# Expert-weight arrival wait moved from the tensor engine to the activation engine in the routed-expert tile loop

A Trainium2 kernel in raw Bass, reviewed for correctness before it was run.

## The reference

~~~python
import numpy as np
import jax
import jax.numpy as jnp
def _softmax(x, axis=-1):
    return jax.nn.softmax(x, axis=axis)
def _gelu(x):
    return jax.nn.gelu(x, approximate=True)
def _silu(x):
    return jax.nn.silu(x)
def _sigmoid(x):
    return jax.nn.sigmoid(x)
def _layernorm(x, axis=-1, eps=1e-05):
    m = jnp.mean(x, axis=axis, keepdims=True)
    v = jnp.var(x, axis=axis, keepdims=True)
    return (x - m) / jnp.sqrt(v + eps)
def _scatter_add(tgt, idx, src, axis=0):
    return tgt.at[idx].add(src)
def _segment_sum(src, seg, n):
    return jax.ops.segment_sum(src, seg, n)
kernel_name = 'mk_xattn_ffn_d2_seqx_r4_2a03cb'
def setup_inputs(seed: int=0):
    np.random.seed(seed)
    _w = jnp.asarray
    def _rec_inputs():
        import jax
        import jax.numpy as jnp
        _rk = jax.random.key(seed)
        x = -0.000929 + 1 * jax.random.normal(jax.random.fold_in(_rk, 1), (4, 512, 512), jnp.float32)
        _lenS = 512 - jax.random.randint(jax.random.fold_in(_rk, 7), (4,), 0, max(1, 512 // 4) + 1, jnp.int32)
        _lenS2 = 1024 - jax.random.randint(jax.random.fold_in(_rk, 8), (4,), 0, max(1, 1024 // 4) + 1, jnp.int32)
        _ctx_2048P = jax.random.normal(jax.random.fold_in(_rk, 11), (4, 16, 512), jnp.float32)
        _ctx_2048c = jax.random.dirichlet(jax.random.fold_in(_rk, 511), 0.3 * jnp.ones((16,), jnp.float32), (4, 1024))
        _ctx_2048t = jnp.einsum('bsk,bkd->bsd', _ctx_2048c, _ctx_2048P)
        _ctx_2048t = _ctx_2048t * jax.lax.rsqrt(jnp.mean(jnp.square(_ctx_2048t)) + 1e-12) * 0.953939
        ctx_2048 = 2.81802e-05 + 1.00001 * (_ctx_2048t + 0.3 * jax.random.normal(jax.random.fold_in(_rk, 611), (4, 1024, 512), jnp.float32))
        _validS = jnp.arange(512)[None, :] < _lenS[:, None]
        _validS2 = jnp.arange(1024)[None, :] < _lenS2[:, None]
        _causal = jnp.tril(jnp.ones((512, 512), dtype=bool))
        mask_BxS2_bk0 = jnp.logical_not(jnp.broadcast_to(_validS2[:, :], (4, 1024)))
        return (x, ctx_2048, mask_BxS2_bk0)
    x, ctx_2048, mask_BxS2_bk0 = _rec_inputs()
    def _L0_xattn_setup():
        import jax, jax.numpy as jnp
        import numpy as np
        from jax import lax
        LN_EPS = 1e-05
        key = jax.random.key(seed)
        ks = jax.random.split(key, 8)
        B, S, T, D = (4, 128, 512, 512)
        scale = 0.02
        return {'Z': jax.random.normal(ks[0], (B, S, D), dtype=jnp.float32), 'kv': jax.random.normal(ks[1], (B, T, D), dtype=jnp.float32), 'decay': jnp.float32(0.9), 'W_in': jax.random.normal(ks[2], (D, D), dtype=jnp.float32) * scale, 'b_in': jnp.zeros((D,), dtype=jnp.float32), 'W_out': jax.random.normal(ks[3], (D, D), dtype=jnp.float32) * scale, 'b_out': jnp.zeros((D,), dtype=jnp.float32), 'gamma': jnp.ones((D,), dtype=jnp.float32), 'beta': jnp.zeros((D,), dtype=jnp.float32)}
    _L0_xattn_all = _L0_xattn_setup()
    _L0_xattn_in = {k: v for k, v in _L0_xattn_all.items() if k in ('decay', 'W_in', 'b_in', 'W_out', 'b_out', 'gamma', 'beta')}
    del _L0_xattn_all
    def _L0_ffn_setup():
        import jax, jax.numpy as jnp
        import numpy as np
        HIDDEN = 512
        INTER = 2048
        SCALE = 64.0
        def fwht(x):
            orig_shape = x.shape
            n = orig_shape[-1]
            x = x.reshape(-1, n)
            h = 1
            while h < n:
                x = x.reshape(-1, n // (2 * h), 2, h)
                a, b = (x[:, :, 0, :], x[:, :, 1, :])
                x = jnp.stack([a + b, a - b], axis=2).reshape(-1, n)
                h *= 2
            return (x / jnp.sqrt(jnp.asarray(n, x.dtype))).reshape(orig_shape)
        key = jax.random.key(seed)
        ks = jax.random.split(key, 8)
        inp = jax.random.normal(ks[0], (4, 512, HIDDEN), dtype=jnp.float32)
        SU_ug = jnp.where(jax.random.bernoulli(ks[1], 0.5, (HIDDEN,)), 1.0, -1.0).astype(jnp.float32)
        SU_dp = jnp.where(jax.random.bernoulli(ks[2], 0.5, (INTER,)), 1.0, -1.0).astype(jnp.float32)
        Wscale_ug = jax.random.uniform(ks[3], (2 * INTER,), jnp.float32, 0.5, 1.5)
        Wscale_dp = jax.random.uniform(ks[4], (HIDDEN,), jnp.float32, 0.5, 1.5)
        W_up = jax.random.normal(ks[5], (INTER, HIDDEN), dtype=jnp.float32) * 0.02
        W_gate = jax.random.normal(ks[6], (INTER, HIDDEN), dtype=jnp.float32) * 0.02
        W_down = jax.random.normal(ks[7], (HIDDEN, INTER), dtype=jnp.float32) * 0.02
        return {'input': inp, 'SU_ug': SU_ug, 'SU_dp': SU_dp, 'Wscale_ug': Wscale_ug, 'Wscale_dp': Wscale_dp, 'W_up': W_up, 'W_gate': W_gate, 'W_down': W_down}
    _L0_ffn_all = _L0_ffn_setup()
    _L0_ffn_in = {k: v for k, v in _L0_ffn_all.items() if k in ('SU_ug', 'SU_dp', 'Wscale_ug', 'Wscale_dp', 'W_up', 'W_gate', 'W_down')}
    del _L0_ffn_all
    def _L1_xattn_setup():
        import jax, jax.numpy as jnp
        import numpy as np
        key = jax.random.key(seed)
        k1, k2, k3 = jax.random.split(key, 3)
        B, S, D, M = (8, 512, 512, 128)
        hidden_states = jax.random.normal(k1, (B, S, D), dtype=jnp.float32)
        memory_tokens = jax.random.normal(k2, (B, M, D), dtype=jnp.float32)
        memory_mask = jax.random.randint(k3, (B, M), 0, 2).astype(jnp.bool_)
        return {'hidden_states': hidden_states, 'memory_tokens': memory_tokens, 'memory_mask': memory_mask}
    _L1_xattn_all = _L1_xattn_setup()
    _L1_xattn_in = {k: v for k, v in _L1_xattn_all.items() if k in ()}
    del _L1_xattn_all
    def _L1_ffn_setup():
        import jax, jax.numpy as jnp
        import numpy as np
        TOP_K = 8
        NUM_EXPERTS = 32
        key = jax.random.key(seed)
        k1, k2, k3, k4, k5 = jax.random.split(key, 5)
        B, S, D, M, E = (4, 256, 512, 192, NUM_EXPERTS)
        return {'hidden_states': jax.random.normal(k1, (B, S, D), dtype=jnp.float32), 'gate_kernel': jax.random.normal(k2, (D, E), dtype=jnp.float32) * 0.02, 'gate_proj': jax.random.normal(k3, (E, D, M), dtype=jnp.float32) * 0.02, 'up_proj': jax.random.normal(k4, (E, D, M), dtype=jnp.float32) * 0.02, 'down_proj': jax.random.normal(k5, (E, M, D), dtype=jnp.float32) * 0.02}
    _L1_ffn_all = _L1_ffn_setup()
    _L1_ffn_in = {k: v for k, v in _L1_ffn_all.items() if k in ('gate_kernel', 'gate_proj', 'up_proj', 'down_proj')}
    del _L1_ffn_all
    return {'x': x, 'ctx_2048': ctx_2048, 'mask_BxS2_bk0': mask_BxS2_bk0, 'L0_xattn_decay': _L0_xattn_in['decay'], 'L0_xattn_W_in': _L0_xattn_in['W_in'], 'L0_xattn_b_in': _L0_xattn_in['b_in'], 'L0_xattn_W_out': _L0_xattn_in['W_out'], 'L0_xattn_b_out': _L0_xattn_in['b_out'], 'L0_xattn_gamma': _L0_xattn_in['gamma'], 'L0_xattn_beta': _L0_xattn_in['beta'], 'L0_ffn_SU_ug': _L0_ffn_in['SU_ug'], 'L0_ffn_SU_dp': _L0_ffn_in['SU_dp'], 'L0_ffn_Wscale_ug': _L0_ffn_in['Wscale_ug'], 'L0_ffn_Wscale_dp': _L0_ffn_in['Wscale_dp'], 'L0_ffn_W_up': _L0_ffn_in['W_up'], 'L0_ffn_W_gate': _L0_ffn_in['W_gate'], 'L0_ffn_W_down': _L0_ffn_in['W_down'], 'L1_ffn_gate_kernel': _L1_ffn_in['gate_kernel'], 'L1_ffn_gate_proj': _L1_ffn_in['gate_proj'], 'L1_ffn_up_proj': _L1_ffn_in['up_proj'], 'L1_ffn_down_proj': _L1_ffn_in['down_proj']}
def reference(x, ctx_2048, mask_BxS2_bk0, L0_xattn_decay, L0_xattn_W_in, L0_xattn_b_in, L0_xattn_W_out, L0_xattn_b_out, L0_xattn_gamma, L0_xattn_beta, L0_ffn_SU_ug, L0_ffn_SU_dp, L0_ffn_Wscale_ug, L0_ffn_Wscale_dp, L0_ffn_W_up, L0_ffn_W_gate, L0_ffn_W_down, L1_ffn_gate_kernel, L1_ffn_gate_proj, L1_ffn_up_proj, L1_ffn_down_proj):
    import jax
    import jax.numpy as jnp
    def _L0_xattn_ref(Z, kv, decay, W_in, b_in, W_out, b_out, gamma, beta):
        import jax, jax.numpy as jnp
        import numpy as np
        from jax import lax
        LN_EPS = 1e-05
        B, T, D = kv.shape
        K = jax.nn.sigmoid(decay)
        x = jnp.einsum('btd,ed->bte', kv, W_in) + b_in
        def scan_fn(s, xt):
            s = K * s + xt
            return (s, s)
        s0 = jnp.zeros((B, D), dtype=kv.dtype)
        _, states = lax.scan(scan_fn, s0, jnp.swapaxes(x, 0, 1))
        states = jnp.swapaxes(states, 0, 1)
        proj = jnp.einsum('btd,ed->bte', states, W_out) + b_out
        summary = jnp.mean(proj, axis=1, keepdims=True)
        y = Z + summary
        mu = jnp.mean(y, axis=-1, keepdims=True)
        var = jnp.mean((y - mu) ** 2, axis=-1, keepdims=True)
        return (y - mu) / jnp.sqrt(var + LN_EPS) * gamma + beta
    def _L0_ffn_ref(input, SU_ug, SU_dp, Wscale_ug, Wscale_dp, W_up, W_gate, W_down):
        import jax, jax.numpy as jnp
        import numpy as np
        HIDDEN = 512
        INTER = 2048
        SCALE = 64.0
        def fwht(x):
            orig_shape = x.shape
            n = orig_shape[-1]
            x = x.reshape(-1, n)
            h = 1
            while h < n:
                x = x.reshape(-1, n // (2 * h), 2, h)
                a, b = (x[:, :, 0, :], x[:, :, 1, :])
                x = jnp.stack([a + b, a - b], axis=2).reshape(-1, n)
                h *= 2
            return (x / jnp.sqrt(jnp.asarray(n, x.dtype))).reshape(orig_shape)
        n = SU_ug.shape[0]
        x = input.reshape(-1, n)
        x = fwht(x * SU_ug) / SCALE
        x_up = x @ W_up.T * (Wscale_ug[:INTER] * SCALE)
        x_gate = x @ W_gate.T * (Wscale_ug[INTER:] * SCALE)
        x = jax.nn.silu(x_gate) * x_up
        x = fwht(x * SU_dp) / SCALE
        x = x @ W_down.T * (Wscale_dp * SCALE)
        return x.reshape(input.shape)
    def _L1_xattn_ref(hidden_states, memory_tokens, memory_mask):
        import jax, jax.numpy as jnp
        import numpy as np
        B, S, D = hidden_states.shape
        scale = 1.0 / jnp.sqrt(jnp.asarray(D, hidden_states.dtype))
        scores = jnp.einsum('bsd,bmd->bsm', hidden_states, memory_tokens) * scale
        neg_inf = jnp.asarray(-1e+30, scores.dtype)
        scores = jnp.where(memory_mask[:, None, :], scores, neg_inf)
        attn = jax.nn.softmax(scores, axis=-1)
        readout = jnp.einsum('bsm,bmd->bsd', attn, memory_tokens)
        valid_b = jnp.any(memory_mask, axis=-1)
        out = jnp.where(valid_b[:, None, None], readout, jnp.zeros_like(readout))
        return out
    def _L1_ffn_ref(hidden_states, gate_kernel, gate_proj, up_proj, down_proj):
        import jax, jax.numpy as jnp
        import numpy as np
        TOP_K = 8
        NUM_EXPERTS = 32
        B, S, D = hidden_states.shape
        T = B * S
        x2d = hidden_states.reshape(T, D)
        router_logits = x2d @ gate_kernel
        routing_weights = jax.nn.softmax(router_logits, axis=-1)
        routing_weights, selected_experts = jax.lax.top_k(routing_weights, TOP_K)
        routing_weights = routing_weights / jnp.sum(routing_weights, axis=-1, keepdims=True)
        flat_experts = selected_experts.reshape(-1)
        sort_idx = jnp.argsort(flat_experts)
        token_rows = sort_idx // TOP_K
        sorted_inputs = jnp.take(x2d, token_rows, axis=0)
        group_sizes = jnp.bincount(flat_experts, length=NUM_EXPERTS).astype(jnp.int32)
        w0 = jax.lax.ragged_dot(sorted_inputs, gate_proj, group_sizes, preferred_element_type=jnp.float32)
        w1 = jax.lax.ragged_dot(sorted_inputs, up_proj, group_sizes, preferred_element_type=jnp.float32)
        inter = jax.nn.silu(w0) * w1
        expert_out = jax.lax.ragged_dot(inter, down_proj, group_sizes, preferred_element_type=jnp.float32)
        unsorted = jnp.take(expert_out, jnp.argsort(sort_idx), axis=0)
        per_token = unsorted.reshape(T, TOP_K, D)
        output = jnp.einsum('BKE,BK->BE', per_token.astype(jnp.float32), routing_weights.astype(jnp.float32))
        return output.reshape(B, S, D)
    x = x + _L0_xattn_ref(_layernorm(x, axis=-1), ctx_2048, L0_xattn_decay, L0_xattn_W_in, L0_xattn_b_in, L0_xattn_W_out, L0_xattn_b_out, L0_xattn_gamma, L0_xattn_beta)
    x = x + _L0_ffn_ref(_layernorm(x, axis=-1), L0_ffn_SU_ug, L0_ffn_SU_dp, L0_ffn_Wscale_ug, L0_ffn_Wscale_dp, L0_ffn_W_up, L0_ffn_W_gate, L0_ffn_W_down)
    x = x + _L1_xattn_ref(_layernorm(x, axis=-1), ctx_2048, mask_BxS2_bk0)
    x = x + _L1_ffn_ref(_layernorm(x, axis=-1), L1_ffn_gate_kernel, L1_ffn_gate_proj, L1_ffn_up_proj, L1_ffn_down_proj)
    return x
_drawn_inputs = setup_inputs
def setup_inputs(seed=0):
    import zlib
    import numpy as np
    out = dict(_drawn_inputs(seed))
    spreads = {'L0_xattn_b_in': (0.0, 0.1),
     'L0_xattn_b_out': (0.0, 0.1),
     'L0_xattn_gamma': (1.0, 0.2),
     'L0_xattn_beta': (0.0, 0.1)}
    factors = {'L0_ffn_Wscale_dp': 3.801,
     'L1_ffn_gate_kernel': 8.0,
     'L1_ffn_gate_proj': 8.0,
     'L1_ffn_up_proj': 8.0,
     'L1_ffn_down_proj': 8.0}
    for name, (base, spread) in spreads.items():
        noise = np.random.default_rng([zlib.crc32(name.encode()), seed]).standard_normal(out[name].shape)
        drawn = base * np.exp(spread * noise) if base else spread * noise
        out[name] = jnp.asarray(drawn.astype(out[name].dtype))
    for name, factor in factors.items():
        out[name] = (out[name] * factor).astype(out[name].dtype)
    return out
~~~

## The kernel before

This version passed the check below.

Parts that the change does not touch are left out, as marked.

~~~python
from contextlib import ExitStack
import numpy as np
import concourse.bass as bass
from concourse import mybir
F32 = mybir.dt.float32
F16 = mybir.dt.float16
U8 = mybir.dt.uint8
I32 = mybir.dt.int32
ALU = mybir.AluOpType
ACT = mybir.ActivationFunctionType
AXX = mybir.AxisListType.X
P = 128
B, S, D, T2 = 4, 512, 512, 1024
KC = D // P
TT = S // P
NT = B * TT
INTER = 2048
FC = INTER // P
NE, M, TOPK = 32, 192, 8
ML = M - P
GU = 2 * M
EW = KC * GU + 2 * D
EH = EW // 2
EL = KC * GU + D
E16 = EW + EL
NTOK = B * S
NTILE = NTOK * TOPK // P + NE
TABLE = NTILE + 8
LIST = NTOK // P
TW = D + NE
U = 8
AHEAD = U // 2
V = 4
NEWTON = 13
MAGIC = 0x5F3759DF
KEYC = T2 // P
EPS = 1e-5
W_S = 256.0
U_S = 32.0
N_S = 32.0
H_S = 64.0
C_S = 64.0
P_S = 1024.0
E_S = 64.0
C_BIN, C_SUG, C_SDP, C_WU, C_WG, C_DEC = 0, KC, 2 * KC, 2 * KC + FC, 2 * KC + 2 * FC, 2 * KC + 3 * FC
NCOL = C_DEC + 1
Q_ROUND = {0: 4, 1: 5, 2: 6, 3: 8}
R_ROUND = {0: 7, 1: 9, 2: 10, 3: 11}
CHOOSE = (None, 3, 3, 2)
def copied_before(q):
    return KC * (q + min(q, B))
def beside(b, slot, place):
    at = 3 * slot + place
    chunks = []
    if b == 0:
# ... lines 56 to 63 left out
    for when, *what in chunks:
        if when == at:
            return what
    return None, None, None
def wait(eng, sem, value):
    if isinstance(value, int) and value <= 0:
        return
    eng.wait_ge(sem, value)
def wait_apart(eng, sem, value, passed):
    eng.wait_ge(sem, value)
    eng.sem_inc(passed, 1)
def build(nc, a_x, a_ctxT, a_ctx, a_mask, a_winT, a_woutT, a_cols, a_rows, a_wug, a_wdT,
          a_gk, a_exp, a_ident, a_had, a_tri, d_exp, d_list, d_tok, a_out):
    ctx = ExitStack()
    with ctx:
        def sb(name, shape, dt):
            return ctx.enter_context(nc.sbuf_tensor(name, shape, dt))
        def sem(name):
            return ctx.enter_context(nc.semaphore(name))
        X = sb("X", [P, NT * D], F32)
        HT = sb("HT", [P, 8192], F32)
        Z = sb("Z", [P, TT, D], F32)
        SUMM = sb("SUMM", [P, B, D], F32)
        ROWS = sb("ROWS", [P, 4, D], F32)
        COLS = sb("COLS", [P, NCOL], F32)
        BIG = sb("BIG", [P, 24576], F32)
        EX = sb("EX", [P, 3072], F32)
# ... lines 91 to 95 left out
        SG = sb("SG", [P, 2, FC], F32)
# ... lines 97 to 105 left out
        RT = sb("RT", [P, 4, TT, NE], F32)
        G = sb("G", [P, 2, TT, NE], F32)
        SEL = sb("SEL", [P, TT, NE], F16)
        SELS = sb("SELS", [P, NE], F16)
        M8 = sb("M8", [P, TT, 8], F32)
        RS = sb("RS", [P, 2, TT], F32)
        RI = sb("RI", [P, 3, TT * NE], I32)
        RP = sb("RP", [P, TT * NE], F32)
        EOFF = sb("EOFF", [P, TT, NE], F32)
        POS = sb("POS", [P, 2, TT, 8], I32)
        IDS = sb("IDS", [P, NT], I32)
        IDC = sb("IDC", [P, 2, TT], I32)
        TROW = sb("TROW", [P, TABLE], F32)
        first = sb("first", [1, 16], F32)
        PS = ctx.enter_context(nc.psum_tensor("PS", [P, 8, 512], F32))
        def f16(t, start, shape):
            n = int(np.prod(shape)) // 2
            v = t[:, start:start + n].bitcast(F16)
            if len(shape) == 2:
                return v.rearrange("p (a b) -> p a b", a=shape[0])
            return v
        def f32(t, start, shape):
            v = t[:, start:start + int(np.prod(shape))]
            if len(shape) == 2:
                return v.rearrange("p (a b) -> p a b", a=shape[0])
            return v
        cxT = [f32(BIG, i * 4096, (KC, T2)) for i in range(B)]
        winT = f32(BIG, 16384, (KC, D))
# ... lines 134 to 138 left out
        WA = [f32(X, TT * D, (FC, P)), f32(X, 2 * TT * D, (FC, P)), f32(HT, 2048, (FC, P))]
        WB = f32(X, 3 * TT * D, (FC, P))
# ... lines 141 to 148 left out
        def had_hi(b, k):
            return hid[:, bass.ds((b % 2) * (2 * KC * S) + k * S, S)]
        def had_lo(b, k):
            return hid[:, bass.ds((b % 2) * (2 * KC * S) + (KC + k) * S, S)]
        Z16 = Z[:, :, :].bitcast(F16)
        uh = [Z16[:, :, k * 2 * P:k * 2 * P + P] for k in range(KC)]
# ... lines 155 to 195 left out
        def ex(n, dt=F32, p=P):
            v = EX[0:p, o[0]:o[0] + n]
            o[0] += n
            return v if dt is F32 else v.bitcast(dt)
        IDX = ex(NE * LIST + 1, I32)
        TCMP = ex(TABLE // 2, F16)
        CE = ex(1)
        CI = ex(2, I32)
        CH = ex(1, F16)
        TWK = ex(4 * TABLE, p=1).rearrange("p (a t) -> p a t", a=4)
        TAB = ex(5 * TABLE, I32, p=1).rearrange("p (a t) -> p a t", a=5)
        TCUM = ex(NE, I32, p=1)
        GIX = ex(U, I32)
        def xt(tile):
            return X[:, bass.ds(tile * D, D)]
        s_const, s_rows, s_wio, s_x, s_gk, s_mask, s_out = (sem(n) for n in (
            "const_landed", "rows_landed", "mixer_weights_landed", "x_landed", "router_landed", "mask_landed", "out_landed"))
# ... lines 213 to 247 left out
        s_lst, s_zst, s_gst, s_res, s_zr, s_spare, s_idx = (sem(n) for n in (
            "lists_cleared", "tokens_stored", "routing_weights_stored", "residual_stored", "zero_row_ready",
            "spare_rows_cleared", "lists_landed"))
        s_tp, s_tq, s_tab = sem("table_product"), sem("table_step"), sem("tables_ready")
        s_wl = sem("expert_landed")
        s_gi = sem("tile_rows_ready")
        s_xg = [sem(f"tile_gathered{i}") for i in range(U)]
        s_add = [sem(f"tile_added{i}") for i in range(V)]
        s_xt, s_xh, s_xl, s_ug, s_es, s_ea, s_at, s_ah2, s_al2, s_ed, s_y = (sem(n) for n in (
            "tile_transposed", "tile_hi", "tile_lo", "tile_gate_up", "tile_silu", "tile_hidden", "hidden_transposed",
            "hidden_t_hi", "hidden_t_lo", "tile_down", "tile_weighted"))
        block = ctx.enter_context(nc.Block())
        @block.sync
        def _(sp):
# ... lines 262 to 284 left out
            def load_half(e, h):
                src = a_exp[bass.ds(e, 1), :, h * EH:(h + 1) * EH].rearrange("a p w -> p (a w)")
                sp.dma_start(est[h], src).then_inc(s_est[h], 16)
            def store_half(e, h):
                dst = d_exp[bass.ds(e, 1), :, :].rearrange("a p w -> p (a w)")
                nl = (EH, EL - EH)[h]
                sp.dma_start(dst[:, h * EH:(h + 1) * EH], eoh).then_inc(s_eo, 16)
# ... lines 292 to 339 left out
            def load_expert(e, h):
                src = d_exp[bass.ds(e, 1), :, :].rearrange("a p w -> p (a w)")
                sp.dma_start(we[:, h * E16:(h + 1) * E16], src).then_inc(s_wl, 16)
            load_expert(0, 0)
            sp.wait_ge(s_wl, 16)
            load_expert(1, 1)
            sp.wait_ge(s_zr, 1)
# ... lines 347 to 350 left out
            sp.dma_start(IDX[:, 0:NE * LIST], d_list.rearrange("(p c) a -> p (c a)", p=P)).then_inc(s_idx, 16)
            sp.wait_ge(s_tab, 1)
            with sp.Fori(1, NE // 2) as i:
                for h in range(2):
                    wait_apart(sp, s_wl, i * 32 + 16 * h, s_spassed)
                    done = sp.value_load(TCUM[0:1, bass.ds(i * 2 + (h - 2), 1)], min_val=1, max_val=NTILE + 1)
                    sp.wait_ge(s_ed, done)
                    load_expert(i * 2 + h, h)
# ... lines 359 to 361 left out
        def _(pool):
# ... lines 363 to 395 left out
            with pool.Fori(0, B // 2) as it:
                for j in range(2):
                    wait_apart(pool, s_pos, it * 2 + (j + 1), s_ppassed)
                    for t in range(TT):
                        for c in range(TOPK):
                            pool.indirect_dma_start(d_list, bass.IndirectOffsetOnAxis(ap=POS[:, j, t, c:c + 1], axis=0),
                                                    IDC[:, j, t:t + 1], None).then_inc(s_ids[j], 16)
                for j in range(2):
                    pool.wait_ge(s_ids[j], it * (16 * TT * TOPK) + 16 * TT * TOPK)
                pool.sem_inc(s_idu, 1)
            pool.wait_ge(s_idx, 16)
            pool.wait_ge(s_tab, 1)
            pool.wait_ge(s_zst, 16 * B)
            pool.wait_ge(s_gst, 16 * B)
            pool.wait_ge(s_res, 16 * B)
            pool.wait_ge(s_spare, 32)
            def gather(t, u, n):
                col = pool.value_load(TAB[0:1, 3, bass.ds(t, 1)], min_val=0, max_val=NE * LIST)
                if n is not None:
                    pool.wait_ge(s_add[u % V], n * 16 + 16)
                pool.tensor_copy(GIX[:, u:u + 1], IDX[:, bass.ds(col, 1)]).then_inc(s_gi, 1)
                wait_apart(pool, s_gi, t + 1, s_ppassed)
                pool.indirect_dma_start(xg[u], None, d_tok, bass.IndirectOffsetOnAxis(ap=GIX[:, u:u + 1], axis=0))\
                    .then_inc(s_xg[u], 16)
            def add(t, u):
                first = pool.value_load(TAB[0:1, 4, bass.ds(t, 1)], min_val=0, max_val=NTILE - 1)
                for w in range(V):
                    pool.wait_ge(s_add[w], ((first + (V - 1 - w)) // V) * 16 + 16)
                wait_apart(pool, s_y, t + 1, s_ppassed)
                pool.indirect_dma_start(a_out, bass.IndirectOffsetOnAxis(ap=GIX[:, u:u + 1], axis=0), yt[u % V], None,
                                        compute_op=ALU.add).then_inc(s_add[u % V], 16)
            for t in range(AHEAD):
# ... lines 428 to 437 left out
        def _(act):
# ... lines 439 to 475 left out
            def ffn_chunks(b, first, last):
                with act.Fori(first // 2, last // 2) as i:
                    for p in range(2):
                        ffn_chunk(b * FC + i * 2 + p, bass.ds(i * 2 + p, 1), p)
                        split_half(b * (FC // 2) + i, p)
            fold_split_hi(0)
# ... lines 482 to 500 left out
            def round_hi(q, k, dst, bank):
                transposed_hi(q * 4 + (k + 1), dst, bank, H_S)
            def second_half(b, following):
                for f in range(FC // 2, FC):
                    ffn_chunk(b * FC + f, slice(f, f + 1), f % 2)
                    split_half(b * (FC // 2) + f // 2, f % 2)
                    following(f)
            def next_ffn(b):
                def work(f):
                    if f in (9, 10):
                        for k in (2 * f - 18, 2 * f - 17):
                            chunk_hi(b, k)
                    if 11 <= f < 15:
                        hadamard_hi(b, f - 11)
                return work
            def next_queries(f):
                if f in (9, 10):
                    for k in (2 * f - 18, 2 * f - 17):
                        round_hi(Q_ROUND[0], k, had_hi(0, k), 2 + k % 2)
            with act.Fori(0, B - 1) as b:
                ffn_chunks(b, 0, FC // 2)
                second_half(b, next_ffn(b + 1))
            ffn_chunks(B - 1, 0, FC // 2)
            second_half(B - 1, next_queries)
            def keys_hi(b):
                act.wait_ge(s_cT, b * 16 + 16)
                act.activation(cTh[b % 2], cTst if b else cT0, ACT.Copy, scale=C_S).then_inc(s_cth, 1)
            def values_hi(b):
                act.wait_ge(s_cN, b * 16 + 16)
                if b:
                    act.wait_ge(s_val, 1)
                act.activation(cNh[b % 2], cNst, ACT.Copy, scale=C_S).then_inc(s_cnh, 1)
            def exp_tile(t):
                act.wait_ge(s_nm, t + 1)
                wait(act, s_pt, t)
                act.activation(pr, sc, ACT.Exp, bias=attn[:, t % 2, 1:2], accum_out=attn[:, t % 2, 2:3])\
                    .then_inc(s_p, 1)
            def router_exp(b):
                act.wait_ge(s_dif, b + 1)
                act.activation(RT[:, 3, :, :], RT[:, 2, :, :], ACT.Exp).then_inc(s_rex, 1)
            def side(b, slot, place):
                what, of, k = beside(b, slot, place)
                if what == "q":
                    round_hi(Q_ROUND[of], k, had_hi(of, k), 7)
                elif what == "r":
                    round_hi(R_ROUND[of], k, rh[:, k, :], 7)
            act.wait_ge(s_gk, 16)
            act.activation(gkh[:, :, :], gk[:, :, :], ACT.Copy, scale=E_S).then_inc(s_gkh, 1)
            act.wait_ge(s_dn, B * FC)
            keys_hi(0)
            values_hi(0)
            exp_tile(0)
            for b in range(B):
                for slot in range(TT):
                    t = b * TT + slot
                    act.wait_ge(s_pt, t + 1)
                    wait(act, s_rd, t)
                    act.activation(pTh, PS[:, 4:6, :].rearrange("p b (c n) -> p (b c) n", n=P), ACT.Copy, scale=P_S)\
                        .then_inc(s_pth, 1)
                    side(b, slot, 0)
                    if slot == CHOOSE[b]:
                        router_exp(b - 1)
                    side(b, slot, 1)
                    if t < NT - 1:
                        exp_tile(t + 1)
                    if slot == (1 if b else 0) and b < B - 1:
                        keys_hi(b + 1)
                    if slot == (2 if b else 1) and b < B - 1:
                        values_hi(b + 1)
                    side(b, slot, 2)
            for k in range(KC):
                round_hi(R_ROUND[B - 1], k, rh[:, k, :], k)
            router_exp(B - 1)
            def tile_hi(t, p):
                act.wait_ge(s_xt, t + 1)
                act.activation(xh[p], PS[:, p, :].rearrange("p (k n) -> p k n", n=P), ACT.Copy, scale=H_S).then_inc(s_xh, 1)
            def tile_silu(t, p):
                act.wait_ge(s_ug, t + 1)
                act.activation(eg[p], PS[:, 2 + p, 0:M], ACT.Silu, scale=1.0 / (H_S * E_S)).then_inc(s_es, 1)
            def hidden_hi(t, p):
                act.wait_ge(s_at, t + 1)
                act.activation(eah[p], PS[:, 4, 0:2 * P], ACT.Copy).then_inc(s_ah2, 1)
            tile_hi(0, 0)
            tile_hi(1, 1)
            tile_silu(0, 0)
            with act.Fori(0, NTILE // U) as it:
                for u in range(U):
                    t = it * U + u
                    act.wait_ge(s_ug, t + 1)
                    tile_hi(t + 2, u % 2)
                    hidden_hi(t, u % 2)
                    tile_silu(t + 1, (u + 1) % 2)
        @block.vector
        def _(dve):
            v = nc.vector
            v.memset(ones, 1.0).then_inc(s_pre, 1)
            dve.wait_ge(s_const, 16)
            v.tensor_scalar(SG[:, :, :], COLS[:, C_WU:C_WU + 2 * FC].rearrange("p (a f) -> p a f", a=2),
                            1.0 / (W_S * D ** 0.5), None, ALU.mult).then_inc(s_pre, 1)
            dve.wait_ge(s_pre, 2)
            v.scalar_tensor_tensor(SG[:, 0, :], SG[:, 0, :], U_S, COLS[:, C_SDP:C_SDP + FC], ALU.mult, ALU.mult)\
                .then_inc(s_pre, 1)
            dve.wait_ge(s_dec, 1)
            v.tensor_tensor_scan(vrow, sm[:, 0:1].to_broadcast([P, T2]), ones, 0.0, ALU.mult, ALU.add)\
                .then_inc(s_pre, 1)
            dve.wait_ge(s_pre, 4)
            v.reduce_sum(sm[:, 1:2], vrow, AXX).then_inc(s_pre, 1)
            dve.wait_ge(s_pre, 5)
            v.tensor_scalar(sm[:, 2:2 + KC], COLS[:, C_BIN:C_BIN + KC], sm[:, 1:2], 1.0 / T2, ALU.mult, ALU.mult)\
                .then_inc(s_pre, 1)
            for b in range(B):
                dve.wait_ge(s_cx[b], 16)
                for k in range(KC):
                    if b or k:
                        dve.wait_ge(s_ttr, b * KC + k)
                    v.tensor_tensor_reduce(out=junk, in0=cxT[b][:, k, :], in1=vrow[:, ::-1], scale=1.0, scalar=0.0,
                                           op0=ALU.mult, op1=ALU.add, accum_out=cm[:, k, b:b + 1]).then_inc(s_ttr, 1)
            def fold_split_lo(s):
                dve.wait_ge(s_sh, s + 1)
                v.scalar_tensor_tensor(Sl, WA[s % 3], W_S, Sh, ALU.mult, ALU.subtract).then_inc(s_sl, 1)
            def fold_lo(s):
                dve.wait_ge(s_w2h, s + 1)
                v.scalar_tensor_tensor(w2l[:, :, s * P:(s + 1) * P], PS[:, 4:8, :].rearrange("p g (c n) -> p (g c) n", n=P),
                                       1.0 / N_S, w2h[:, :, s * P:(s + 1) * P], ALU.mult, ALU.subtract).then_inc(s_w2l, 1)
            def ffn_weights_lo(first, last):
                for c in range(first, last):
                    dve.wait_ge(s_wuh, c + 1)
                    v.scalar_tensor_tensor(wug[:, c, KC * 512:2 * KC * 512], wst[c].rearrange("p k f -> p (k f)"), W_S,
                                           wug[:, c, 0:KC * 512], ALU.mult, ALU.subtract).then_inc(s_wul, 1)
            def moments(n, src):
                for t in range(TT):
                    v.bn_stats(st[:, t, :], src(t)).then_inc(s_bn, 1)
                for t in range(TT):
                    wait_apart(dve, s_bn, n * TT + (t + 1), s_passed)
                    v.bn_aggr(mv[:, t, :], st[:, t, :]).then_inc(s_mv, 1)
                dve.wait_ge(s_mv, n * TT + TT)
            def inverse_root(m):
                steps = m * NEWTON
                var, half, y, work = (nw[:, i, :] for i in range(4))
                v.tensor_scalar(var, mv[:, :, 1], EPS, None, ALU.add).then_inc(s_nw, 1)
                dve.wait_ge(s_nw, steps + 1)
                v.tensor_scalar(work.bitcast(I32), var.bitcast(I32), 1, None, ALU.logical_shift_right).then_inc(s_nw, 1)
                dve.wait_ge(s_nw, steps + 2)
                v.tensor_scalar(y.bitcast(I32), work.bitcast(I32), -1, MAGIC, ALU.mult, ALU.add).then_inc(s_nw, 1)
                v.tensor_scalar(half, var, -0.5, None, ALU.mult).then_inc(s_nw, 1)
                for i in range((NEWTON - 4) // 3):
                    dve.wait_ge(s_nw, steps + (4 + 3 * i))
                    v.tensor_tensor(work, y, half, ALU.mult).then_inc(s_nw, 1)
                    dve.wait_ge(s_nw, steps + (5 + 3 * i))
                    v.tensor_tensor(work, work, y, ALU.mult).then_inc(s_nw, 1)
                    dve.wait_ge(s_nw, steps + (6 + 3 * i))
                    v.scalar_tensor_tensor(y, work, 1.5, y, ALU.add, ALU.mult).then_inc(s_nw, 1)
                dve.wait_ge(s_nw, steps + NEWTON)
            def normalise(used, tile, rstd, dst):
# ... lines 655 to 695 left out
            def summ(b):
                return SUMM[:, :, :].rearrange("p b d -> p (b d)")[:, bass.ds(b * D, D)]
            def chunk_lo(b, k):
                dve.wait_ge(s_thi, b * 8 + (k + 1))
# ... lines 700 to 789 left out
            with dve.Fori(0, FC // 4) as i:
                for p in range(2):
                    ffn_chunk((B - 1) * FC + i * 2 + p, bass.ds(i * 2 + p, 1), p)
                    split_half((B - 1) * (FC // 2) + i, p)
            for f in range(FC // 2, FC):
# ... lines 795 to 855 left out
            def place(b):
# ... lines 857 to 871 left out
                dve.wait_ge(s_idu, b // 2 + 1)
                v.tensor_copy(IDC[:, j, :], IDS[:, bass.ds(b * TT, TT)]).then_inc(s_idc, 1)
                dve.wait_ge(s_idc, b + 1)
                dve.wait_ge(s_ro, steps + (5 + TT))
# ... lines 876 to 960 left out
            trow = TROW[0:1, :]
            v.tensor_scalar(TAB[:, 0, :], erow, NE - 1.0, None, ALU.min).then_inc(s_tq, 1)
            v.tensor_scalar(TAB[:, 1, :], erow, NE - 1.0, 1.0, ALU.min, ALU.add).then_inc(s_tq, 1)
            v.scalar_tensor_tensor(TWK[:, 0, :], erow, float(LIST), trow, ALU.mult, ALU.add).then_inc(s_tq, 1)
            v.tensor_tensor(TWK[:, 2, :], trow, start, ALU.subtract).then_inc(s_tq, 1)
            v.tensor_scalar(TCUM[:, :], PS[0:1, 2, 2 * TABLE:2 * TABLE + NE], 1.0, None, ALU.add).then_inc(s_tq, 1)
            dve.wait_ge(s_tq, 10)
            v.tensor_scalar(TAB[:, 2, :], TAB[:, 0, :], 1, None, ALU.bitwise_and).then_inc(s_tq, 1)
            v.tensor_scalar(TAB[:, 1, :], TAB[:, 1, :], 16, None, ALU.mult).then_inc(s_tq, 1)
            v.tensor_tensor(TWK[:, 1, :], TWK[:, 0, :], start, ALU.subtract).then_inc(s_tq, 1)
            v.scalar_tensor_tensor(TWK[:, 3, :], erow, float(NE), TWK[:, 2, :], ALU.is_ge, ALU.mult).then_inc(s_tq, 1)
            dve.wait_ge(s_tq, 15)
            v.tensor_scalar(TAB[:, 2, :], TAB[:, 2, :], E16, None, ALU.mult).then_inc(s_tq, 1)
            v.tensor_scalar(TAB[:, 3, :], TWK[:, 1, :], float(NE * LIST), None, ALU.min).then_inc(s_tq, 1)
            v.tensor_tensor(TAB[:, 4, :], TWK[:, 3, :], start, ALU.add).then_inc(s_tq, 1)
            dve.wait_ge(s_tq, 18)
            dve.wait_ge(s_zr, 2)
            dve.sem_inc(s_tab, 1)
            def tile_lo(t, p):
                dve.wait_ge(s_xh, t + 1)
# ... lines 981 to 990 left out
            def weigh(t, u, n):
                e = dve.value_load(TAB[0:1, 0, bass.ds(t, 1)], min_val=0, max_val=NE - 1)
                dve.wait_ge(s_ed, t + 2)
                dve.wait_ge(s_add[u % V], n * 16 + 16)
                v.tensor_scalar(yt[u % V], PS[:, 5 + u % 2, :], xg[u][:, bass.ds(e + D, 1)], None, ALU.mult).then_inc(s_y, 1)
            tile_lo(0, 0)
            tile_lo(1, 1)
# ... lines 998 to 1006 left out
        def _(pe):
# ... lines 1008 to 1047 left out
            def three(out, lh, ll, rh, rl, first, last_group):
                mm(out, lh, rh, start=first, stop=False)
                mm(out, lh, rl, start=False, stop=False)
                return mm(out, ll, rh, start=False, stop=last_group)
            def up_gate(F, b, pair, p):
                for half, done, read in ((1, s_g, s_silu), (0, s_u, s_a)):
                    if not isinstance(F, int) or F:
                        pe.wait_ge(read, F)
                    for k in range(KC):
                        at = k * 512 + (half * 2 + p) * P
                        wh, wl = (wug_cols(pair, at + i * KC * 512) for i in range(2))
                        last = three(PS[:, 1 - half, :], wh, wl, had_hi(b, k), had_lo(b, k), k == 0, k == KC - 1)
                    last.then_inc(done, 1)
            def wug_cols(pair, at):
                if isinstance(pair, int):
                    return wug[:, pair, at:at + P]
                return wug[:, :, :].rearrange("p c f -> p (c f)")[:, bass.ds(pair * (2 * KC * 512) + at, P)]
            def down(F, f, p, first, end):
                pe.wait_ge(s_al, F + 1)
                for t in range(TT):
                    a, b_ = ah[p][:, t * P:(t + 1) * P], al[p][:, t * P:(t + 1) * P]
                    fs = slice(f, f + 1) if isinstance(f, int) else bass.ds(f, 1)
                    rh, rl = w2h[:, fs, :].rearrange("p a d -> p (a d)"), w2l[:, fs, :].rearrange("p a d -> p (a d)")
                    last = three(PS[:, 4 + t, :], a, b_, rh, rl, first, end)
# ... lines 1072 to 1095 left out
            pe.wait_ge(s_w2l, 4)
            def second_half(b, q, following):
                for f in range(FC // 2, FC - 1):
                    if f == 9:
                        pe.wait_ge(s_h, q * TT + TT)
                    if f in (9, 10):
                        for k in (2 * f - 18, 2 * f - 17):
                            chunk_in_turn(q * 8, k)
                    if f >= 11 and following is not None:
                        hadamard(following, f - 11)
                    ffn_step(b, f // 2, f % 2)
            with pe.Fori(0, B - 1) as b:
# ... lines 1108 to 1143 left out
                pe.wait_ge(s_sel, b + 1)
                pe.wait_ge(s_ss, b + 1)
                for t in range(TT):
                    out = PS[:, 7, t * NE:(t + 1) * NE]
                    mm(out, tri[:, 0, :], SEL[:, t, :], start=True, stop=False)
                    for before in range(t):
                        mm(out, tri[:, 2, :], SEL[:, before, :], start=False, stop=False)
                    last = mm(out, tri[:, 2, :], SELS[:, :], start=False, stop=True)
                last.then_inc(s_rkp, 1)
            pe.wait_ge(s_gkl, 1)
            def side(b, slot, place):
                what, of, k = beside(b, slot, place)
                if what == "q":
                    chunk_alone(ROWS, Q_ROUND[of], k, max(b - 1, 0))
                elif what == "r":
                    chunk_alone(Z, R_ROUND[of], k, of)
                elif what == "logits":
                    logits(R_ROUND[of])
                elif what == "rank":
                    rank(of)
            scores(0)
            pe.wait_ge(s_x2, NT)
            for b in range(B):
                for slot in range(TT):
                    t = b * TT + slot
                    pe.wait_ge(s_p, t + 1)
                    wait(pe, s_ptl, t)
                    for c in range(KEYC):
                        last = nc.tensor.transpose(PS[:, 4 + c // 4, (c % 4) * P:(c % 4 + 1) * P], pr[:, c * P:(c + 1) * P], ident[:, :])
                    last.then_inc(s_pt, 1)
                    side(b, slot, 0)
                    if t < NT - 1:
                        scores(t + 1)
                    side(b, slot, 1)
                    pe.wait_ge(s_ptl, t + 1)
                    wait(pe, s_xr, t)
                    if slot == 0:
                        pe.wait_ge(s_cnl, b + 1)
                    for c in range(KEYC):
                        last = three(PS[:, 6, :], pTh[:, c, :], pTl[:, c, :], cNh[b % 2][:, c, :], cNl[b % 2][:, c, :],
                                     c == 0, c == KEYC - 1)
                    last.then_inc(s_rd, 1)
                    side(b, slot, 2)
            pe.wait_ge(s_h, TT * (R_ROUND[B - 1] + 1))
            for k in range(KC):
                transpose_chunk(Z, k, k)
            logits(R_ROUND[B - 1])
            rank(B - 1)
            pe.wait_ge(s_ss, B + 1)
            mm(PS[0:NE, 0, 0:1], SELS[:, :], tri[:, 2, 0:1], start=True, stop=True).then_inc(s_tp, 1)
            pe.wait_ge(s_tq, 3)
            mm(PS[0:NE, 1, 0:1], tri[0:NE, 1, 0:NE], CH[0:NE, 0:1], start=True, stop=True).then_inc(s_tp, 1)
            pe.wait_ge(s_tq, 6)
            mm(PS[0:1, 2, 0:TABLE], tri[0:NE, 2, 0:1], TCMP[0:NE, :], start=True, stop=True)
            mm(PS[0:1, 2, TABLE:2 * TABLE], CH[0:NE, 0:1], TCMP[0:NE, :], start=True, stop=True)
            mm(PS[0:1, 2, 2 * TABLE:2 * TABLE + NE], CH[0:NE, 1:2], tri[0:NE, 3, 0:NE], start=True, stop=True)\
                .then_inc(s_tp, 1)
            pe.wait_ge(s_tab, 1)
            def tile_transpose(t, u, n):
                pe.wait_ge(s_xg[u], n * 16 + 16)
                for k in range(KC):
                    last = nc.tensor.transpose(PS[:, u % 2, k * P:(k + 1) * P], xg[u][:, k * P:(k + 1) * P], ident[:, :])
                last.then_inc(s_xt, 1)
            def weights_at(t):
                return pe.value_load(TAB[0:1, 2, bass.ds(t, 1)], min_val=0, max_val=E16)
            def landing(t):
                return pe.value_load(TAB[0:1, 1, bass.ds(t, 1)], min_val=16, max_val=16 * NE)
            def tile_up(t, p, at):
                for k in range(KC):
                    hi = we[:, bass.ds(at + k * GU, GU)]
                    lo = we[:, bass.ds(at + (EW + k * GU), GU)]
                    last = three(PS[:, 2 + p, 0:GU], xh[p][:, k, :], xl[p][:, k, :], hi, lo, k == 0, k == KC - 1)
                last.then_inc(s_ug, 1)
            def hidden_transpose(p):
                nc.tensor.transpose(PS[:, 4, 0:P], ea[p][:, 0:P], ident[:, :])
                nc.tensor.transpose(PS[:, 4, P:2 * P], ea[p][:, P:2 * P], ident[:, :]).then_inc(s_at, 1)
            def tile_down(t, p, at):
                pe.wait_ge(s_al2, t + 1)
                bank = PS[:, 5 + p, :]
                w0h, w1 = KC * GU, KC * GU + D
                hi, lo = we[:, bass.ds(at + w0h, D)], we[:, bass.ds(at + (EW + w0h), D)]
                stack = we[:, bass.ds(at + w1, D)]
                three(bank, eah[p][:, 0:P], eal[p][:, 0:P], hi, lo, True, False)
                mm(bank, eah[p][:, P:2 * P], stack, start=False, stop=False)
                mm(bank, eal[p][:, P:2 * P], stack, start=False, stop=True).then_inc(s_ed, 1)
            tile_transpose(0, 0, 0)
            tile_transpose(1, 1, 0)
            pe.wait_ge(s_xl, 1)
            landed, at = landing(0), weights_at(0)
            pe.wait_ge(s_wl, landed)
            tile_up(0, 0, at)
            with pe.Fori(0, NTILE // U) as it:
                for u in range(U):
                    t = it * U + u
                    tile_transpose(t + 2, (u + 2) % U, it + (u + 2) // U)
                    landed, following = landing(t + 1), weights_at(t + 1)
                    pe.wait_ge(s_wl, landed)
                    pe.wait_ge(s_ea, t + 1)
                    hidden_transpose(u % 2)
                    tile_up(t + 1, (u + 1) % 2, following)
                    if u == 0:
                        at = weights_at(t)
                    tile_down(t, u % 2, at)
                    at = following
def kernel(x, ctx_2048, mask_BxS2_bk0, L0_xattn_decay, L0_xattn_W_in, L0_xattn_b_in, L0_xattn_W_out,
           L0_xattn_b_out, L0_xattn_gamma, L0_xattn_beta, L0_ffn_SU_ug, L0_ffn_SU_dp, L0_ffn_Wscale_ug,
           L0_ffn_Wscale_dp, L0_ffn_W_up, L0_ffn_W_gate, L0_ffn_W_down, L1_ffn_gate_kernel, L1_ffn_gate_proj,
           L1_ffn_up_proj, L1_ffn_down_proj):
    import concourse.bacc as bacc
    from concourse.bass_utils import run_bass_kernel_spmd
    asc = np.ascontiguousarray
    def column(v):
        return np.reshape(np.asarray(v), (-1, P)).T
    ws = np.asarray(L0_ffn_Wscale_ug)
    cols = asc(np.concatenate([column(L0_xattn_b_in), column(L0_ffn_SU_ug), column(L0_ffn_SU_dp),
                               column(ws[:INTER]), column(ws[INTER:]),
                               np.broadcast_to(np.reshape(np.asarray(L0_xattn_decay), (1, 1)), (P, 1))], axis=1))
    rows = asc(np.broadcast_to(np.stack([np.asarray(L0_xattn_gamma), np.asarray(L0_xattn_beta),
                                         np.asarray(L0_xattn_b_out), np.asarray(L0_ffn_Wscale_dp)])[None], (P, 4, D)))
    gate, up, down = (np.asarray(a) for a in (L1_ffn_gate_proj, L1_ffn_up_proj, L1_ffn_down_proj))
    gu = np.concatenate([gate, up], axis=2)
    gu = np.reshape(np.transpose(np.reshape(gu, (NE, KC, P, 2 * M)), (0, 2, 1, 3)), (NE, P, KC * 2 * M))
    experts = asc(np.concatenate([gu, down[:, :P], np.concatenate([down[:, P:], down[:, P:]], axis=1)], axis=2))
    h = np.array([[1.0]])
    while h.shape[0] < P:
        h = np.block([[h, h], [h, -h]])
    before = np.triu(np.ones((P, P)))
    wug = [np.reshape(np.asarray(w).T, (KC, P, FC // 2, 2 * P)) for w in (L0_ffn_W_up, L0_ffn_W_gate)]
    wug = asc(np.reshape(np.transpose(np.concatenate(wug, axis=3), (2, 1, 0, 3)), (FC // 2, P, KC * 4 * P)))
    xin = np.asarray(x)
    arrays = {
        "x": asc(np.reshape(xin, (B * S, D))),
        "ctxT": asc(np.transpose(np.asarray(ctx_2048), (0, 2, 1))),
        "ctx": asc(np.asarray(ctx_2048)),
        "mask": asc(np.broadcast_to(np.reshape(np.asarray(mask_BxS2_bk0), (1, B * T2)), (P, B * T2))),
        "winT": asc(np.asarray(L0_xattn_W_in).T),
        "woutT": asc(np.asarray(L0_xattn_W_out).T),
        "cols": cols,
        "rows": rows,
        "wug": wug,
        "wdT": asc(np.asarray(L0_ffn_W_down).T),
        "gk": asc(np.asarray(L1_ffn_gate_kernel)),
        "experts": experts,
        "ident": np.eye(P, dtype=np.float32),
        "had": asc(np.stack([h, -h], axis=1).astype(np.float16)),
        "tri": asc(np.stack([before - np.eye(P), before, np.ones((P, P)), np.eye(P)], axis=1).astype(np.float16)),
    }
    nc = bacc.Bacc("TRN2", target_bir_lowering=False, num_devices=1)
    args = [nc.dram_tensor(f"in_{n}", a.shape, mybir.dt.from_np(a.dtype), kind="ExternalInput").ap() for n, a in arrays.items()]
    split = nc.dram_tensor("split_experts", (NE, P, E16), F16, kind="Internal").ap()
    lists = nc.dram_tensor("token_lists", (P * NE * LIST, 1), I32, kind="Internal").ap()
    table = nc.dram_tensor("token_table", (NTOK + P, TW), F32, kind="Internal").ap()
    out = nc.dram_tensor("out", (NTOK + P, D), F32, kind="ExternalOutput").ap()
    build(nc, *args, split, lists, table, out)
    r = run_bass_kernel_spmd(nc, [{f"in_{n}": a for n, a in arrays.items()}], core_ids=[0])
    return np.reshape(r.results[0]["out"][:NTOK], xin.shape)
~~~

## The change

The expert loop should leave the tensor engine fewer waits and register loads per tile. The wait for a tile's expert weights moves to ScalarE, ahead of the copy that makes the tile's high half. The tensor engine inherits that ordering through the semaphores it already waits on. A `s_ug` wait on ScalarE, already covered by the previous `tile_silu`, is dropped.

~~~diff
--- before.py
+++ after.py
@@ -571,23 +571,25 @@
             for k in range(KC):
                 round_hi(R_ROUND[B - 1], k, rh[:, k, :], k)
             router_exp(B - 1)
             def tile_hi(t, p):
+                landed = act.value_load(TAB[0:1, 1, bass.ds(t, 1)], min_val=16, max_val=16 * NE)
+                act.wait_ge(s_wl, landed)
                 act.wait_ge(s_xt, t + 1)
                 act.activation(xh[p], PS[:, p, :].rearrange("p (k n) -> p k n", n=P), ACT.Copy, scale=H_S).then_inc(s_xh, 1)
             def tile_silu(t, p):
                 act.wait_ge(s_ug, t + 1)
                 act.activation(eg[p], PS[:, 2 + p, 0:M], ACT.Silu, scale=1.0 / (H_S * E_S)).then_inc(s_es, 1)
             def hidden_hi(t, p):
                 act.wait_ge(s_at, t + 1)
                 act.activation(eah[p], PS[:, 4, 0:2 * P], ACT.Copy).then_inc(s_ah2, 1)
+            act.wait_ge(s_tab, 1)
             tile_hi(0, 0)
             tile_hi(1, 1)
             tile_silu(0, 0)
             with act.Fori(0, NTILE // U) as it:
                 for u in range(U):
                     t = it * U + u
-                    act.wait_ge(s_ug, t + 1)
                     tile_hi(t + 2, u % 2)
                     hidden_hi(t, u % 2)
                     tile_silu(t + 1, (u + 1) % 2)
         @block.vector
@@ -1205,10 +1207,8 @@
                     last = nc.tensor.transpose(PS[:, u % 2, k * P:(k + 1) * P], xg[u][:, k * P:(k + 1) * P], ident[:, :])
                 last.then_inc(s_xt, 1)
             def weights_at(t):
                 return pe.value_load(TAB[0:1, 2, bass.ds(t, 1)], min_val=0, max_val=E16)
-            def landing(t):
-                return pe.value_load(TAB[0:1, 1, bass.ds(t, 1)], min_val=16, max_val=16 * NE)
             def tile_up(t, p, at):
                 for k in range(KC):
                     hi = we[:, bass.ds(at + k * GU, GU)]
                     lo = we[:, bass.ds(at + (EW + k * GU), GU)]
@@ -1228,17 +1228,14 @@
                 mm(bank, eal[p][:, P:2 * P], stack, start=False, stop=True).then_inc(s_ed, 1)
             tile_transpose(0, 0, 0)
             tile_transpose(1, 1, 0)
             pe.wait_ge(s_xl, 1)
-            landed, at = landing(0), weights_at(0)
-            pe.wait_ge(s_wl, landed)
-            tile_up(0, 0, at)
+            tile_up(0, 0, weights_at(0))
             with pe.Fori(0, NTILE // U) as it:
                 for u in range(U):
                     t = it * U + u
                     tile_transpose(t + 2, (u + 2) % U, it + (u + 2) // U)
-                    landed, following = landing(t + 1), weights_at(t + 1)
-                    pe.wait_ge(s_wl, landed)
+                    following = weights_at(t + 1)
                     pe.wait_ge(s_ea, t + 1)
                     hidden_transpose(u % 2)
                     tile_up(t + 1, (u + 1) % 2, following)
                     if u == 0:
~~~

## The check

The check is the build for the chip, then a run in the instruction-level simulator with its race detector on. The run must end, and the outputs must be finite and agree with the reference within bounds. The ways it can end:

A. it passes
B. a data race: two accesses to the same memory (SBUF, PSUM or DRAM) that nothing orders, a PSUM bank conflict among them
C. a semaphore race: a wait that different increments can meet, or an increment or clear that is not ordered with a wait and can change what the wait sees
D. deadlock or hang: instructions wait on each other for ever, whether the build finds the cycle, the simulator stops, or the run times out
E. NaN or inf turns up in an output or on the way
F. wrong values: finite, but they differ from the reference by more than the check allows
G. a read of memory that was never written or still holds another tile's data, or an access out of bounds
H. the build refuses the kernel: no space, an operand or instruction that the hardware rules do not allow, or a check of the builder such as low-precision accumulation
I. the chip stops the program with an error

## The review, before the run

**Weights `we`: the DMA writes, the tensor engine reads.** PE no longer waits on `s_wl`, so the order must be transitive.
- For tile 0, ScalarE waits `s_wl >= landed` and then increments `s_xh`. The vector engine's `tile_lo` waits `s_xh`, and PE runs `pe.wait_ge(s_xl, 1)` before `tile_up(0, 0, weights_at(0))`.
- For tile t+1, PE waits `s_ea >= t+1`, the hidden product of tile t. That product needs `tile_silu(t)`. In ScalarE order `tile_silu(t)` follows `tile_hi(t+1)`, both in the prologue and in trip t-1. So the weights of t+1 have landed before `tile_up(t+1)`.
- `tile_down(t)` follows `tile_up(t)` on the same engine.
- Overwriting a half still waits `s_ed >= done`, which is unchanged.

**Dropped `act.wait_ge(s_ug, t + 1)`.** It kept `tile_hi(t+2)` from overwriting `xh[p]` while `tile_up(t)` read it. `tile_silu(t)` waits the same value. It is the last item of trip t-1, or the prologue call for t = 0. In addition, `s_xt >= t+3` comes from a transpose that PE issues after `tile_up(t)`. This is safe twice over, also across the `Fori` edge.

**`TAB` read on ScalarE.** `act.wait_ge(s_tab, 1)` stands before the first `value_load`, and `s_tab` is raised after all table steps. The largest index is 159 + 2 = 161, below TABLE = 168. Entries are 16·(min(erow, 31)+1), so 16 to 512, inside the declared limits. The prologue wait adds no cycle, because PE already needed `s_tab` before its first transpose.

**`s_wl` counts.** There are 32 loads of 16, which makes 512. SP waits for each load before issuing the next, so no two loads share a value range. Padding tiles ask for 512, which arrives.

**Deadlock, the least trusted place.** `tile_hi(t+2)` now stands before `hidden_hi(t)` on the in-order ScalarE, and `tile_down(t)` needs `hidden_hi(t)`. The load of expert e waits for the last tile L of expert e-2.
- If expert e-1 has n tiles, e starts at F = L+n+1. ScalarE asks for it in trip t = L+n-1, when only the `hidden_hi` calls up to L+n-2 have been issued.
- So n >= 2 is safe. With n = 2, trip L+1 blocks until `tile_down(L)`, whose `hidden_hi(L)` went out in trip L.
- With n = 1, ScalarE waits for weights that wait for `tile_down(t)`, which waits for ScalarE. That hangs.
- The old code, looking one tile ahead on PE, only needed n >= 1.

So the kernel now requires more than 128 tokens for each of experts 1 to 30. Does the data give that?
- There are 16384 assignments over 32 experts, 512 on average, or four tiles.
- Skew comes from components shared by a batch. The pooled summary has a spread near 0.4 per element and the attention mean near 0.5, against an individual spread near 2. That is about a tenth of the variance.
- Router logits have a spread near 3.6, and the eighth-of-32 cut lies near 2.4.
- Averaged over four different batches, an expert's mean offset has a spread near 0.6. The worst of 32 is then near -1.3, which gives a selection rate of about 0.14, or roughly 300 tokens and three tiles.
- Falling to 128 tokens needs an offset near -2.9, more than four spreads out.

The hang is real for skewed routing but unlikely on these inputs.

**PSUM.** Banks 0 and 1 are rewritten by `tile_transpose(t+2)` only after PE passed `s_ea >= t`, as before. Bank 4 and banks 5 and 6 keep their `s_al2` chain. No new reader or writer appears.

**Build.** `value_load`, a wait on a loaded register, and two dynamic waits before one compute instruction all occur in the passing version. Only the engine is new.

**Numerics.** No arithmetic, scale, shape or dtype changes.

Chances: A 84%, B 3%, C 2%, D 8%, E 0.5%, F 1%, G 0.5%, H 1%, I 0%.

Forecast: A

## The result

The version passed the check.

## Which parts matter

Each of these was run through the same check:

- the change without its part at lines 575 to 575 (from `act.wait_ge(s_xt, t + 1)`) of the kernel before: failed with a data race ("RaceCondition: Single-core race (core 0) / READ(BIG) without proper synchronization with prior op WRITE(BIG) that updates expert_landed to 48, but this READ only waited on expert_landed >= 32. The prior op is SDMA packets on HWDGE queue of SP (qSPDynamicHW) engines 0,1,2,3,4,5,6,7,8,9,10,11,12,13,14,15 (#241 on engine 0). / Prior Instruction I-220 :  SP DMACopy out=[dt.float16@BIG_set:[[49152, 128], [1, 4608]], R64[SP_bcreg0_lo:SP_bcreg0_hi]] in=[dt.float16@split_experts_set:R[SP_tmp_218][[4608, 128], [1, 4608]], R64[SP_bcreg0_lo:SP_bcreg0_hi]] queue=qSP")
- the change without its part at lines 589 to 589 (from `act.wait_ge(s_ug, t + 1)`) of the kernel before: passed the check

## Why

The riskiest move is taking PE's wait on `s_wl` away while PE still reads `we`. The order now runs through ScalarE.

- **Tiles in the loop.** In trip t, ScalarE runs `tile_hi(t + 2, u % 2)`, which holds `act.wait_ge(s_wl, landed)`, and then `tile_silu(t + 1, (u + 1) % 2)`. In trip t+1, PE runs `pe.wait_ge(s_ea, t + 1)` with its own t, so it needs the hidden product of tile t+1, which follows that silu. Only then does it start `tile_up` of tile t+2. The vector lines that raise `s_ea` are left out.
- **First tiles.** Tile 1 is covered the same way by the prologue. Tile 0 goes through `s_xh`, the vector engine's low half and `pe.wait_ge(s_xl, 1)`.

The run with the two lines inserted at line 575 left out decides that this wait is needed. It stopped with "READ(BIG) without proper synchronization with prior op WRITE(BIG) that updates expert_landed to 48", and the read had only waited for 32. Counting 16 per load in code order, 48 is the third load, `load_expert(2, 0)`, which replaces expert 0's half of the buffer. Which path gave the read its 32 is not shown.

Small slips would break the chain (not run). With the wait after the activation that raises `s_xh`, tile 0 loses this path, though the first load still reaches PE another way: SP runs `sp.wait_ge(s_wl, 16)` before the `IDX` load, and the gathers wait for that load through `s_idx`. With the wait after `tile_silu(t + 1)`, the loop loses it.

**The dropped `s_ug` wait.** It kept `tile_hi(t+2)` from overwriting `xh[p]` while `tile_up(t)` read it. `tile_silu(t)`, the last ScalarE call before trip t, already waits `s_ug >= t + 1`. The run that keeps the old line passes and so does the full change, so on these inputs the check does not need the line.

**Table reads.** `act.wait_ge(s_tab, 1)` precedes ScalarE's first `value_load`. The last index is 161, below TABLE = 168. `s_wl` ends at 32 × 16 = 512, the highest value asked for. SP waits for each load before issuing the next, so loads do not share a count. Leaving out the `s_tab` wait was not run.

**Slot reuse against the look-ahead.** In ScalarE code order, `tile_hi(t+2)` precedes `hidden_hi(t)`. The holder is SP's load of expert e, behind `sp.wait_ge(s_ed, done)`, which needs the last tile L of expert e-2. If expert e-1 has n tiles, expert e starts at tile L+n+1 and ScalarE waits for it in trip L+n-1. By then `hidden_hi` has been issued only up to tile L+n-2.

With n = 2 that includes tile L, so `tile_down(L)` can finish and the load can go. With n = 1 it does not: ScalarE waits for the load, the load for `tile_down(L)`, and that for `hidden_hi(L)`. The old PE wait looked one tile ahead and needed only n >= 1.

The run ended, so these inputs did not meet the cycle. No run shows a routing with a one-tile expert, and tokens per expert are not printed. The hang there is worked out from the code. It also takes the one `s_ed` increment beyond the `tile_down` calls, implied by `dve.wait_ge(s_ed, t + 2)`, to come before the loop, in left-out lines.

## On a chip

The ordering rests on semaphores, and the Trainium skill's DMA page (DMA: Bandwidth & Descriptors) says the full increment of 16 means the data has landed, so the chain does not depend on simulator timing. By the printed code, and if the extra `s_ed` increment comes before the loop, a routing that gives one of experts 1 to 30 a single tile would hang on a chip as well, except where every expert before it is empty. Whether moving the wait saves any time is shown by nothing here.

## The review in hindsight

The forecast was right. The deciding step was following the weights through ScalarE's program order: "So the weights of t+1 have landed before `tile_up(t+1)`." The run without the inserted lines confirms that this wait is what orders the read. The review also closed the dropped `s_ug` wait by naming `tile_silu(t)`, and the full change, which passed without the old line, agrees that it was spare.

It found the real cost of the change as well, the need for two tiles in an expert where one had been enough, and worked it out in trip numbers. The step from there to "unlikely on these inputs" is the weak one. It rests on estimated spreads of router logits, not on counts of tokens per expert. The passing run bears it out for these inputs only.

One small gap: for banks 0 and 1 it cites `s_ea >= t`, which says nothing at t = 0. There the cover for bank 0 is `pe.wait_ge(s_xl, 1)` in the prologue.

## What to carry to other kernels

When a wait moves to another engine, follow the reader's remaining waits back to it for the first tile and for a tile in the loop; here that chain held, and without the moved wait the race detector fired. Before dropping a wait, check whether an earlier call on the same in-order engine already waited for at least the same value, with no clear or decrement of that semaphore in between. Also count how many tiles ahead the moved wait now looks, and compare that with the work the awaited load itself needs from the waiting engine: a pass on one data-dependent routing does not cover the others.
